# A change to a kernel

A Trainium2 kernel in Tile for eight cores. Each change is traced through the code before it is run; then its result is given, and at the end why.

## The inputs

From the reference program:

~~~python
kernel_name = 'mk_pixart_seq_d1_seqx_r4_846424'
~~~

The reference program's inputs, by name, type and shape, before any split over the cores:

~~~text
x: bfloat16 [32, 256, 256]
cond_1024: bfloat16 [32, 256]
ctx_1024: bfloat16 [32, 256, 256]
L0_xcond_W_mod: bfloat16 [256, 1536]
L0_xcond_b_mod: bfloat16 [1536]
L0_xcond_W_qkv: bfloat16 [256, 768]
L0_xcond_b_qkv: bfloat16 [768]
L0_xcond_W_proj: bfloat16 [256, 256]
L0_xcond_b_proj: bfloat16 [256]
L0_xcond_W_qc: bfloat16 [256, 256]
L0_xcond_b_qc: bfloat16 [256]
L0_xcond_W_kvc: bfloat16 [256, 512]
L0_xcond_b_kvc: bfloat16 [512]
L0_xcond_W_cproj: bfloat16 [256, 256]
L0_xcond_b_cproj: bfloat16 [256]
L0_xcond_W_mlp1: bfloat16 [256, 1024]
L0_xcond_b_mlp1: bfloat16 [1024]
L0_xcond_W_mlp2: bfloat16 [1024, 256]
L0_xcond_b_mlp2: bfloat16 [256]
~~~

## The kernel

This version passes the check below. Lines that stand in the diff are not repeated here, as marked.

~~~python
import numpy as np
from concourse import bass, mybir
from concourse.kernels.custom_comms.mesh import tile_mesh_allgather_device
BF = mybir.dt.bfloat16
F32 = mybir.dt.float32
ACT = mybir.ActivationFunctionType
ALU = mybir.AluOpType
ET = mybir.EngineType
LN_EPS = 1e-6
NB = 4
EXP_SET = "natural_log_exp_and_others"
GELU_SET = "gelu_apprx_tanh_and_others"
P = "L0_xcond_"
def input_shard_spec():
    s = ("core_a", "core_b", "hbm")
    return {"x": (s, None, None), "ctx_1024": (s, None, None), "cond_1024": (s, None)}
class Kern:
    def __init__(self, tc, ins, outs):
        self.tc, self.nc, self.ins, self.out = tc, tc.nc, ins, outs[0]
    def w(self, name):
        return self.ins[P + name]
    def load_w(self, eng, name, cols=None):
        src = self.w(name)
        K, N = src.shape
        k = K // 128
        t = self.const.tile([128, k, N], BF, name="sb_" + name)
        eng.dma_start(out=t[:], in_=src.rearrange("(k p) n -> p k n", p=128))
        return t
    def setup(self):
        nc, tc, ins = self.nc, self.tc, self.ins
        c = self.const
        nc.scalar.preload_act_table_set(EXP_SET)
        self.ident = c.tile([128, 128], BF, name="ident")
        nc.gpsimd.memset(self.ident[:], 1.0)
        nc.gpsimd.affine_select(out=self.ident[:], in_=self.ident[:], pattern=[[-1, 128]], compare_op=ALU.is_equal, fill=0.0,
                                base=0, channel_multiplier=1)
        self.warm = c.tile([128, 512], BF, name="warm")
        nc.vector.memset(self.warm[:], 0.0)
        self.mhalf = c.tile([128, 2], F32, name="mhalf")
        nc.vector.memset(self.mhalf[:], -0.5)
        self.epsc = c.tile([128, 1], F32, name="epsc")
        nc.vector.memset(self.epsc[:], LN_EPS)
        self.ones = c.tile([1, 256], BF, name="ones")
        nc.vector.memset(self.ones[:], 1.0)
        mk = c.tile([128, 4, 2, 16], BF, name="mk_src")
        nc.vector.memset(mk[:], 0.0)
        nc.vector.memset(mk[:, :, 0, :], 1.0)
        self.mk = mk
        x, ctx, wmod = ins["x"], ins["ctx_1024"], self.w("W_mod")
        x0 = c.tile([128, 1, 2, 256], BF, name="x0")
        xr = c.tile([128, NB - 1, 2, 256], BF, name="xr")
        c0 = c.tile([128, 1, 2, 256], BF, name="c0")
        cr = c.tile([128, NB - 1, 2, 256], BF, name="cr")
        self.x = [x0[:, 0]] + [xr[:, b] for b in range(NB - 1)]
        self.ctx = [c0[:, 0]] + [cr[:, b] for b in range(NB - 1)]
        def tok(src, lo, hi):
            return src[lo:hi].rearrange("b (t p) h -> p b t h", p=128)
        nc.sync.dma_start(out=x0[:], in_=tok(x, 0, 1))
        self.cond = c.tile([2 * NB, 128], BF, name="cond")
# ... lines 60 to 92 stand in the diff
        for b in range(NB):
            for a in ("s", "c"):
                t = c.tile([128, 2, 16, 17], BF, name=f"vx{a}{b}")
                nc.gpsimd.memset(t[:, :, :, 16:17], 1.0)
                self.vx[a, b] = t
        self.R = c.tile([128, 2 * NB, 2, 2, 8], F32, name="Rall")
    def masks(self):
        nc, c = self.nc, self.const
        prod = c.tile([128, 128], F32, name="mk_prod")
        nc.vector.tensor_tensor(out=prod[:], in0=self.ident[:], in1=self.mk[:].rearrange("p a b c -> p (a b c)"), op=ALU.mult)
# ... lines 103 to 128 stand in the diff
        nc.tensor.transpose(ps[:, 0, 0:12], self.rowsB[:], self.ident[0:12, 0:12])
        self.b1 = c.tile([128, 8], F32, name="b1")
        self.bv = c.tile([128, 4], BF, name="bv")
        nc.vector.tensor_copy(out=self.bv[:], in_=ps[:, 0, 0:4])
        nc.vector.tensor_copy(out=self.b1[:], in_=ps[:, 0, 4:12])
# ... lines 134 to 140 stand in the diff
                                 rhs=self.scT[:, :, k], start=k == 0, stop=k == 1)
        t = c.tile([128, 4, NB], F32, name=f"mod{which}")
        o = base // 128
        nc.vector.tensor_tensor(out=t[:], in0=ps[:, 0:4 * NB].rearrange("p (i b) -> p i b", b=NB),
# ... lines 145 to 200 stand in the diff
            nc.scalar.activation(out=rs[:], in_=rs[:], func=ACT.Exp, scale=-0.5)
        else:
            nc.gpsimd.tensor_scalar(out=rs[:], in0=mv[:, :, 1], scalar1=LN_EPS, scalar2=None, op0=ALU.add)
            nc.gpsimd.tensor_tensor(out=rs[:], in0=rs[:], in1=self.mhalf[:], op=ALU.pow)
# ... lines 205 to 211 stand in the diff
        nc = self.nc
        ps = self.ps.tile([128, 2, 256], BF, name="pT", tag="ot")
        for f in range(2):
            for t in range(2):
                nc.tensor.transpose(ps[:, f, t * 128:(t + 1) * 128], src[:, t, f * 128:(f + 1) * 128], self.ident[:])
        o = self.wk.tile([128, 2, 256], BF, name=name, tag=name, bufs=bufs)
        if mod is None:
            nc.vector.tensor_copy(out=o[:], in_=ps[:])
        else:
            m = self.mod[mod]
            for f in range(2):
# ... lines 223 to 257 stand in the diff
        par, j = divmod(r, 4)
        return f, par, j
    def scores(self, key, i0, widths):
        nc = self.nc
# ... lines 262 to 268 stand in the diff
                i += 1
        for kb in range(2):
            for i in where:
                f, par, j = self.head_id(i)
                nc.tensor.matmul(where[i][:, kb * 256:(kb + 1) * 256],
# ... lines 274 to 280 stand in the diff
    def av(self, key, f):
        nc = self.nc
        a, b = key
        o = self.ps.tile([128, 2, 8, 17], F32, name="po", tag="ot")
        for i in range(8 * f, 8 * f + 8):
            _, par, j = self.head_id(i)
            hl = 2 * j + par
            pt = self.pt.pop((key, i))
            for t in range(2):
                for kb in range(2):
                    nc.tensor.matmul(o[:, t, hl, :], lhsT=pt[:, kb * 256 + t * 128:kb * 256 + t * 128 + 128],
                                     rhs=self.vx[key][:, kb, f * 8 + hl, :], start=kb == 0, stop=kb == 1)
        r = self.R[:, (0 if a == "s" else NB) + b, f]
        nc.vector.reciprocal(out=r, in_=o[:, :, :, 16])
        if f == 0:
            self.at[key] = self.wk.tile([128, 2, 256], BF, name="at", tag="at", bufs=3)
        nc.vector.tensor_tensor(out=self.at[key][:, :, f * 128:(f + 1) * 128].rearrange("p t (h d) -> p t h d", d=16),
                                in0=o[:, :, :, 0:16], in1=r.unsqueeze(3).to_broadcast([128, 2, 8, 16]), op=ALU.mult)
    def proj(self, key, nm):
        nc = self.nc
        a, b = key
        W = self.Wpg[b] if a == "s" else self.Wcproj
        src = self.T["at" + a, b]
# ... lines 304 to 318 stand in the diff
        w = 4 // n
# ... lines 320 to 326 stand in the diff
            for i, b in enumerate(bs):
                for k in range(2):
                    nc.tensor.matmul(pv[:, mi, i, :], lhsT=self.W1[:, k, m * 128:(m + 1) * 128], rhs=self.T["x2", b][:, k, :],
                                     start=k == 0, stop=k == 1)
# ... lines 331 to 388 stand in the diff
                last = (a, b) == ("c", NB - 1)
                pr = start[a, b] + (6 if a == "s" else 10)
# ... lines 391 to 417 stand in the diff
            self.simulate(tasks, order, gate_at, load)
# ... lines 419 to 431 stand in the diff
        def ready(d):
            r = 0.0
            for nm in d["deps"]:
                if nm not in fin:
# ... lines 436 to 467 stand in the diff
                        i += 1
                        n += 1
                continue
            best, cand = None, []
            for d in pend:
# ... lines 473 to 480 stand in the diff
            if best is None:
                nxt = [r for r in cand if r > t] + ([tr] if tr is not None else [])
# ... lines 483 to 508 stand in the diff
def kernel(tc, ins, outs):
    nc = tc.nc
# ... lines 511 to 517 stand in the diff
        tile_mesh_allgather_device(tc, every[:], K.y[:].rearrange("p b t h -> p (b t h)"), "R p f -> S p R f",
                                   replica_groups=[list(range(8))])
        ov = outs[0].rearrange("(r b) (t p) h -> p r b t h", r=8, p=128)
        for r in range(8):
            nc.sync.dma_start(out=ov[:, r], in_=every[:, r, :].rearrange("p (b t h) -> p b t h", b=NB, t=2))
~~~

## The check

Each version is built for the chip and then run in the instruction-level simulator with its race detector on. The run must end, and the outputs must be finite and agree with the reference within bounds. A version can fail by a data race, a semaphore race, a deadlock, NaN or inf, wrong values, a read of memory that it has not written, or a refusal by the build. The simulator fills memory that was never written with NaN and refuses most reads of bytes that still belong to an earlier tile. Tile gives a tile its slot at its first write; tiles of one tag take their slots in the order in which the code first writes them, while other ready work may be reordered; a deadlock over slots is found when the kernel is built.

## Change 1, to the kernel above

~~~diff
--- before.py
+++ after.py
@@ -60,33 +60,34 @@
         nc.scalar.dma_start(out=self.cond[:], in_=ins["cond_1024"].rearrange("b (k c) -> (b k) c", c=128))
         self.Wmod = c.tile([128, 2, 1536], BF, name="Wmod")
         nc.sync.dma_start(out=self.Wmod[:, :, 0:512], in_=wmod[:, 0:512].rearrange("(k p) n -> p k n", p=128))
-        self.rowsA = c.tile([12, 128], BF, name="rowsA")
-        nc.scalar.dma_start(out=self.rowsA[:], in_=self.w("b_mod").rearrange("(r c) -> r c", c=128))
+        self.rowsA = c.tile([16, 128], BF, name="rowsA")
+        nc.scalar.dma_start(out=self.rowsA[0:12, :], in_=self.w("b_mod").rearrange("(r c) -> r c", c=128))
+        nc.scalar.dma_start(out=self.rowsA[12:14, :], in_=self.w("b_qkv")[0:256].rearrange("(r c) -> r c", c=128))
+        nc.sync.dma_start(out=self.rowsA[14:16, :], in_=self.w("b_qc").rearrange("(r c) -> r c", c=128))
         self.Wqkv = self.load_w(nc.sync, "W_qkv")
         self.brow = {}
         def row(eng, n, lo, hi):
             t = c.tile([1, hi - lo], BF, name=f"row_{n}{lo}")
             eng.dma_start(out=t[:], in_=self.w(n)[lo:hi].unsqueeze(0))
             self.brow[n, lo] = t
-        row(nc.scalar, "b_qkv", 0, 256)
         nc.sync.dma_start(out=xr[:], in_=tok(x, 1, NB))
         nc.sync.dma_start(out=self.Wmod[:, :, 512:1536], in_=wmod[:, 512:1536].rearrange("(k p) n -> p k n", p=128))
         self.rowsB = c.tile([12, 128], BF, name="rowsB")
         row(nc.sync, "b_mod", 512, 768)
+        row(nc.sync, "b_mod", 1280, 1536)
         row(nc.sync, "b_proj", 0, 256)
         nc.sync.dma_start(out=self.rowsB[0:2, :], in_=self.w("b_qkv")[512:768].rearrange("(r c) -> r c", c=128))
         nc.sync.dma_start(out=self.rowsB[2:4, :], in_=self.w("b_kvc")[256:512].rearrange("(r c) -> r c", c=128))
         nc.sync.dma_start(out=self.rowsB[4:12, :], in_=self.w("b_mlp1").rearrange("(r c) -> r c", c=128))
         self.Wproj = self.load_w(nc.sync, "W_proj")
-        row(nc.sync, "b_qc", 0, 256)
         self.Wqc = self.load_w(nc.sync, "W_qc")
         nc.sync.dma_start(out=c0[:], in_=tok(ctx, 0, 1))
         self.Wkvc = self.load_w(nc.sync, "W_kvc")
         self.Wcproj = self.load_w(nc.sync, "W_cproj")
         row(nc.sync, "b_cproj", 0, 256)
+        self.b2 = c.tile([NB, 256], BF, name="b2")
+        nc.sync.dma_start(out=self.b2[:], in_=self.w("b_mlp2")[:].partition_broadcast(NB))
         nc.sync.dma_start(out=cr[:], in_=tok(ctx, 1, NB))
-        row(nc.sync, "b_mod", 1280, 1536)
-        row(nc.sync, "b_mlp2", 0, 256)
         self.W1 = self.load_w(nc.sync, "W_mlp1")
         self.W2 = self.load_w(nc.sync, "W_mlp2")
         self.vx = {}
@@ -103,26 +104,24 @@
         self.mask = c.tile([128, 2], F32, name="mask")
         nc.vector.reduce_sum(out=self.mask[:, 0:1], in_=prod[:], axis=mybir.AxisListType.X)
         nc.vector.tensor_scalar(out=self.mask[:, 1:2], in0=self.mask[:, 0:1], scalar1=-1.0, scalar2=1.0, op0=ALU.mult, op1=ALU.add)
-        self.sel = c.tile([NB, NB, 128], BF, name="sel")
-        nc.vector.tensor_copy(out=self.sel[:], in_=self.ident[0:NB, 0:NB].unsqueeze(2).to_broadcast([NB, NB, 128]))
     def warm_up(self, n):
-        ps = self.ps.tile([128, 512], F32, name="pw", tag="ot")
+        ps = self.ps.tile([128, 256], F32, name="pw", tag="ot")
         for _ in range(n):
-            self.nc.tensor.matmul(ps[:], lhsT=self.warm[:, 0:128], rhs=self.warm[:], start=True, stop=True)
+            self.nc.tensor.matmul(ps[:], lhsT=self.warm[:, 0:128], rhs=self.warm[:, 0:256], start=True, stop=True)
     def silu(self):
         nc, c = self.nc, self.const
         ps = self.ps.tile([128, 2, 256], BF, name="psl", tag="ot")
         cT = ps[:, 0, 0:2 * NB]
         nc.tensor.transpose(cT, self.cond[:], self.ident[0:2 * NB, 0:2 * NB])
-        nc.tensor.transpose(ps[:, 0, 16:28], self.rowsA[:], self.ident[0:12, 0:12])
+        nc.tensor.transpose(ps[:, 0, 16:32], self.rowsA[:], self.ident[0:16, 0:16])
         e = c.tile([128, 2 * NB], F32, name="sl_e")
         nc.scalar.activation(out=e[:], in_=cT, func=ACT.Exp, scale=-1.0)
         nc.vector.tensor_scalar(out=e[:], in0=e[:], scalar1=1.0, scalar2=None, op0=ALU.add)
         nc.vector.reciprocal(out=e[:], in_=e[:])
         self.scT = c.tile([128, NB, 2], BF, name="scT")
         nc.vector.tensor_tensor(out=self.scT[:].rearrange("p b k -> p (b k)"), in0=cT, in1=e[:], op=ALU.mult)
-        self.bA = c.tile([128, 12], F32, name="bA")
-        nc.vector.tensor_copy(out=self.bA[:], in_=ps[:, 0, 16:28])
+        self.bA = c.tile([128, 16], F32, name="bA")
+        nc.vector.tensor_copy(out=self.bA[:], in_=ps[:, 0, 16:32])
     def bias_T(self):
         nc, c = self.nc, self.const
         ps = self.ps.tile([128, 2, 256], BF, name="pbT", tag="ot")
@@ -134,7 +133,7 @@
     def mod_cols(self, which):
         nc, c = self.nc, self.const
         base = 0 if which == 0 else 768
-        ps = self.ps.tile([128, 512], F32, name="pmod", tag="ot")
+        ps = self.ps.tile([128, 256], F32, name="pmod", tag="ot")
         for i in range(4):
             for k in range(2):
                 nc.tensor.matmul(ps[:, i * NB:(i + 1) * NB], lhsT=self.Wmod[:, k, base + i * 128: base + (i + 1) * 128],
@@ -145,56 +144,70 @@
                                 in1=self.bA[:, o:o + 4].unsqueeze(2).to_broadcast([128, 4, NB]), op=ALU.add)
         nc.vector.tensor_scalar(out=t[:, 2:4, :], in0=t[:, 2:4, :], scalar1=1.0, scalar2=None, op0=ALU.add)
         self.mod[which] = t
-    def gate_bc(self, which, b):
-        nc = self.nc
-        lo = 512 if which == 0 else 1280
-        ps = self.ps.tile([128, 512], F32, name="pg", tag="ot")
-        for k in range(2):
-            nc.tensor.matmul(ps[:, 0:256], lhsT=self.scT[:, b, k:k + 1].to_broadcast([128, 128]), rhs=self.Wmod[:, k, lo:lo + 256],
-                             start=k == 0, stop=False)
-        nc.tensor.matmul(ps[:, 0:256], lhsT=self.ones[:, 0:128], rhs=self.brow["b_mod", lo][:], start=False, stop=True)
-        if which == 0:
-            wg = self.const.tile([128, 2, 256], BF, name=f"Wpg{b}")
-            nc.vector.tensor_tensor(out=wg[:], in0=self.Wproj[:], in1=ps[:, 0:256].unsqueeze(1).to_broadcast([128, 2, 256]), op=ALU.mult)
-            self.Wpg[b] = wg
-        else:
-            t = self.const.tile([128, 256], F32, name=f"gate{b}")
-            nc.vector.tensor_copy(out=t[:], in_=ps[:, 0:256])
-            self.gate[b] = t
-    def beff_row(self, a):
-        nc, c = self.nc, self.const
-        W, n, col = (self.Wproj, NB, 0) if a == "s" else (self.Wcproj, 1, 2)
-        ps = self.ps.tile([128, 512], F32, name="pbe", tag="ot")
-        for k in range(2):
-            nc.tensor.matmul(ps[0:n, 0:256], lhsT=self.bv[:, col + k:col + k + 1].to_broadcast([128, n]), rhs=W[:, k, :],
-                             start=k == 0, stop=False)
-        nc.tensor.matmul(ps[0:n, 0:256], lhsT=self.ones[:, 0:n], rhs=self.brow["b_proj" if a == "s" else "b_cproj", 0][:],
-                         start=False, stop=True)
-        t = c.tile([n, 256], BF, name=f"beff{a}")
-        if a == "s":
-            for k in range(2):
-                nc.tensor.matmul(ps[0:n, 256:512], lhsT=self.scT[:, :, k], rhs=self.Wmod[:, k, 512:768], start=k == 0, stop=False)
-            nc.tensor.matmul(ps[0:n, 256:512], lhsT=self.ones[:, 0:n], rhs=self.brow["b_mod", 512][:], start=False, stop=True)
-            g = c.tile([n, 256], F32, name="gateS")
-            nc.vector.tensor_copy(out=g[:], in_=ps[0:n, 256:512])
-            nc.vector.tensor_tensor(out=t[:], in0=ps[0:n, 0:256], in1=g[:], op=ALU.mult)
-        else:
-            nc.vector.tensor_copy(out=t[:], in_=ps[0:n, 0:256])
-        self.beff[a] = t
-    def ln_stats(self, src, key):
+    def rows_to_all(self, src, n, name):
+        d = self.tc.dram_tile([n, src.shape[-1]], BF, name="d_" + name)
+        self.nc.sync.dma_start(out=d[:], in_=src)
+        return d
+    def all_row(self, d, r, name):
+        t = self.const.tile([128, d.shape[-1]], BF, name=name)
+        self.nc.sync.dma_start(out=t[:], in_=d[r].partition_broadcast(128))
+        return t
+    def row_mm(self, name, n, terms, bias):
+        ps = self.ps.tile([n, 256], F32, name=name, tag="ot")
+        for i, (l, r) in enumerate(terms):
+            self.nc.tensor.matmul(ps[:], lhsT=l, rhs=r, start=i == 0, stop=False)
+        self.nc.tensor.matmul(ps[:], lhsT=self.ones[:, 0:n], rhs=bias, start=False, stop=True)
+        return ps
+    def gate_rows(self):
+        nc, c = self.nc, self.const
+        self.rows0 = c.tile([NB, 2, 256], BF, name="rows0")
+        self.g0f = c.tile([NB, 256], F32, name="g0f")
+        ps = self.row_mm("pg", NB, [(self.scT[:, :, k], self.Wmod[:, k, 512:768]) for k in range(2)], self.brow["b_mod", 512][:])
+        nc.vector.tensor_copy(out=self.g0f[:], in_=ps[:])
+        nc.gpsimd.tensor_copy(out=self.rows0[:, 0, :], in_=self.g0f[:])
+    def gate_rows2(self):
+        nc, rows = self.nc, self.rows0
+        ps = self.row_mm("pbe", NB, [(self.bv[:, k:k + 1].to_broadcast([128, NB]), self.Wproj[:, k, :]) for k in range(2)],
+                         self.brow["b_proj", 0][:])
+        nc.vector.tensor_tensor(out=rows[:, 1, :], in0=ps[:], in1=self.g0f[:], op=ALU.mult)
+        d = self.rows_to_all(rows[:].rearrange("n a c -> n (a c)"), NB, "rows0")
+        self.grow = [self.all_row(d, b, f"grow{b}") for b in range(NB)]
+    def gate_apply(self, b):
+        nc = self.nc
+        g = self.grow[b]
+        wg = self.wk.tile([128, 2, 256], BF, name="Wpg", tag="Wpg", bufs=2)
+        nc.gpsimd.tensor_tensor(out=wg[:], in0=self.Wproj[:], in1=g[:, 0:256].unsqueeze(1).to_broadcast([128, 2, 256]), op=ALU.mult)
+        xb = self.wk.tile([128, 2, 256], F32, name="xb", tag="xb", bufs=2)
+        nc.gpsimd.tensor_tensor(out=xb[:], in0=self.x[b], in1=g[:, 256:512].unsqueeze(1).to_broadcast([128, 2, 256]), op=ALU.add)
+        self.Wpg[b], self.xb[b] = wg, xb
+    def cross_rows(self):
+        nc, c = self.nc, self.const
+        ps = self.row_mm("pbe", 1, [(self.bv[:, 2 + k:3 + k], self.Wcproj[:, k, :]) for k in range(2)], self.brow["b_cproj", 0][:])
+        r = c.tile([1, 256], BF, name="rowc")
+        nc.vector.tensor_copy(out=r[:], in_=ps[:])
+        self.beffc = self.all_row(self.rows_to_all(r[:], 1, "rowc"), 0, "beffc")
+    def mlp_rows(self):
+        nc, c = self.nc, self.const
+        ps = self.row_mm("pg", NB, [(self.scT[:, :, k], self.Wmod[:, k, 1280:1536]) for k in range(2)], self.brow["b_mod", 1280][:])
+        rows = c.tile([NB, 2, 256], BF, name="rows1")
+        nc.vector.tensor_copy(out=rows[:, 0, :], in_=ps[:])
+        nc.gpsimd.tensor_tensor(out=rows[:, 1, :], in0=self.b2[:], in1=rows[:, 0, :], op=ALU.mult)
+        d = self.rows_to_all(rows[:].rearrange("n a c -> n (a c)"), NB, "rows1")
+        self.mrow = [self.all_row(d, b, f"mrow{b}") for b in range(NB)]
+    def ln_stats(self, src, key, ts=(0, 1)):
         nc, wk = self.nc, self.wk
-        st = wk.tile([128, 2, 6], F32, name="st", tag="st", bufs=6)
-        mv = wk.tile([128, 2, 2], F32, name="mv", tag="mv", bufs=6)
-        for t in range(2):
+        if 0 in ts:
+            self.lnst[key] = tuple(wk.tile([128, 2, n], F32, name="ln", tag=f"ln{n}", bufs=6) for n in (6, 2, 1))
+        st, mv, nm = self.lnst[key]
+        for t in ts:
             nc.vector.bn_stats(out=st[:, t, :], in_=src[:, t, :])
-        for t in range(2):
+        for t in ts:
             nc.vector.bn_aggr(out=mv[:, t, :], in_=st[:, t, :])
-        nm = wk.tile([128, 2], F32, name="nm", tag="nm", bufs=6)
-        nc.vector.tensor_scalar(out=nm[:], in0=mv[:, :, 0], scalar1=-1.0, scalar2=None, op0=ALU.mult)
-        self.lnst[key] = mv, nm
+        if 1 in ts:
+            nc.vector.tensor_scalar(out=nm[:, :, 0], in0=mv[:, :, 0], scalar1=-1.0, scalar2=None, op0=ALU.mult)
     def ln_apply(self, src, key, eng=None, rs_eng=None):
         nc, wk = self.nc, self.wk
-        mv, nm = self.lnst[key]
+        _, mv, nm = self.lnst[key]
         rs = wk.tile([128, 2], F32, name="rs", tag="rs", bufs=6)
         if rs_eng is nc.scalar:
             nc.scalar.activation(out=rs[:], in_=mv[:, :, 1], func=ACT.Ln, bias=self.epsc[:])
@@ -205,7 +218,7 @@
         xn = wk.tile([128, 2, 256], BF, name="xn", tag="xn", bufs=6)
         eng = eng or nc.gpsimd
         for t in range(2):
-            eng.tensor_scalar(out=xn[:, t, :], in0=src[:, t, :], scalar1=nm[:, t:t + 1], scalar2=rs[:, t:t + 1],
+            eng.tensor_scalar(out=xn[:, t, :], in0=src[:, t, :], scalar1=nm[:, t, :], scalar2=rs[:, t:t + 1],
                               op0=ALU.add, op1=ALU.mult)
         self.xn[key] = xn
     def transpose_to(self, key, src, name, mod=None, b=None, bufs=3):
@@ -223,35 +236,40 @@
                 nc.vector.tensor_scalar(out=o[:, f, :], in0=ps[:, f, :], scalar1=m[:, 2 + f, b:b + 1], scalar2=m[:, f, b:b + 1],
                                         op0=ALU.mult, op1=ALU.add)
         self.T[key] = o
-    def q_proj(self, key, src, W, col0, brow):
-        nc = self.nc
-        ps = self.ps.tile([128, 512], F32, name="pq", tag="ot")
+    def q_proj(self, key, src, W, col0, bcol):
+        nc = self.nc
+        q = self.q[key] = self.wk.tile([128, 2, 256], BF, name="qT", tag="qT", bufs=3)
+        ps = self.ps.tile([128, 2, 256], F32, name="pq", tag="ot")
         for m in range(2):
             for k in range(2):
-                nc.tensor.matmul(ps[:, m * 256:(m + 1) * 256], lhsT=W[:, k, col0 + m * 128:col0 + (m + 1) * 128], rhs=src[:, k, :],
-                                 start=k == 0, stop=False)
-            nc.tensor.matmul(ps[:, m * 256:(m + 1) * 256], lhsT=brow[:, m * 128:(m + 1) * 128], rhs=self.ones[:], start=False, stop=True)
-        q = self.wk.tile([128, 2, 256], BF, name="qT", tag="qT", bufs=3)
-        (nc.scalar.copy if key == ("s", 0) else nc.vector.tensor_copy)(out=q[:], in_=ps[:].rearrange("p (f n) -> p f n", f=2))
-        self.q[key] = q
+                nc.tensor.matmul(ps[:, m, :], lhsT=W[:, k, col0 + m * 128:col0 + (m + 1) * 128], rhs=src[:, k, :], start=k == 0, stop=k == 1)
+        for m in range(2):
+            b = self.bA[:, bcol + m:bcol + m + 1]
+            if key == ("s", 0):
+                nc.scalar.activation(out=q[:, m, :], in_=ps[:, m, :], func=ACT.Identity, bias=b)
+            else:
+                nc.vector.tensor_scalar(out=q[:, m, :], in0=ps[:, m, :], scalar1=b, scalar2=None, op0=ALU.add)
     def k_proj(self, key, src, W, col0):
         nc = self.nc
+        a = key[0]
+        kz = self.kz[key] = self.wk.tile([128, 2, 512], BF, name="kz", tag="kz" + a, bufs=2 if a == "s" else 4)
         ps = self.ps.tile([128, 512], F32, name="pk", tag="ot")
         for m in range(2):
             for k in range(2):
                 nc.tensor.matmul(ps[:, m * 256:(m + 1) * 256], lhsT=W[:, k, col0 + m * 128:col0 + (m + 1) * 128], rhs=src[:, k, :],
                                  start=k == 0, stop=k == 1)
-        kz = self.wk.tile([128, 2, 512], BF, name="kz", tag="kz" + key[0], bufs=2 if key[0] == "s" else 4)
+        src, eng = ps, nc.vector
+        if a == "c":
+            src, eng = self.wk.tile([128, 512], BF, name="kraw", tag="kraw", bufs=2), nc.gpsimd
+            nc.vector.tensor_copy(out=src[:], in_=ps[:])
         for par in range(2):
-            nc.vector.tensor_scalar(out=kz[:, par, :], in0=ps[:], scalar1=self.mask[:, par:par + 1], scalar2=None, op0=ALU.mult)
-        self.kz[key] = kz
+            eng.tensor_scalar(out=kz[:, par, :], in0=src[:], scalar1=self.mask[:, par:par + 1], scalar2=None, op0=ALU.mult)
     def v_proj(self, key, src, W, col0):
         nc = self.nc
         ps = self.ps.tile([128, 2, 256], F32, name="pv", tag="ot")
         for t in range(2):
             for k in range(2):
-                nc.tensor.matmul(ps[:, t, :], lhsT=src[:, k, t * 128:(t + 1) * 128], rhs=W[:, k, col0:col0 + 256],
-                                 start=k == 0, stop=k == 1)
+                nc.tensor.matmul(ps[:, t, :], lhsT=src[:, k, t * 128:(t + 1) * 128], rhs=W[:, k, col0:col0 + 256], start=k == 0, stop=k == 1)
         nc.vector.tensor_copy(out=self.vx[key][:, :, :, 0:16], in_=ps[:].rearrange("p t (h d) -> p t h d", d=16))
     def head_id(self, i):
         f, r = divmod(i, 8)
@@ -262,7 +280,7 @@
         q, kz = self.q[key], self.kz[key]
         tiles, where, i = [], {}, i0
         for w in widths:
-            ps = self.psc.tile([128, w, 512], F32, name="sc", tag=f"sc{w}", bufs=2 if w == 2 else 1)
+            ps = self.psc.tile([128, w, 512], F32, name="sc", tag="sc")
             tiles.append((ps, i, w))
             for n in range(w):
                 where[i] = ps[:, n]
@@ -274,7 +292,7 @@
                                  lhsT=kz[32 * j:32 * j + 32, par, f * 256 + kb * 128:f * 256 + kb * 128 + 128],
                                  rhs=q[32 * j:32 * j + 32, f, :], start=True, stop=True)
         for ps, i, w in tiles:
-            pt = self.wk.tile([128, w, 512], BF, name="pt", tag=f"pt{w}", bufs=10 if w == 2 else 8)
+            pt = self.wk.tile([128, w, 512], BF, name="pt", tag="pt", bufs=12)
             nc.scalar.activation(out=pt[:], in_=ps[:], func=ACT.Exp, scale=0.25)
             for n in range(w):
                 self.pt[key, i + n] = pt[:, n]
@@ -304,15 +322,19 @@
         ps = self.ps.tile([128, 2, 256], F32, name="pp", tag="ot")
         for t in range(2):
             for k in range(2):
-                nc.tensor.matmul(ps[:, t, :], lhsT=src[:, k, t * 128:(t + 1) * 128], rhs=W[:, k, :], start=k == 0, stop=False)
-            bl = self.sel[:, b, :] if a == "s" else self.ones[:, 0:128]
-            nc.tensor.matmul(ps[:, t, :], lhsT=bl, rhs=self.beff[a][:], start=False, stop=True)
-        res = self.x[b] if a == "s" else self.x1[b][:]
-        o = self.wk.tile([128, 2, 256], F32, name=nm, tag=nm, bufs=4)
-        nc.vector.tensor_tensor(out=o[:], in0=ps[:], in1=res, op=ALU.add)
+                nc.tensor.matmul(ps[:, t, :], lhsT=src[:, k, t * 128:(t + 1) * 128], rhs=W[:, k, :], start=k == 0, stop=k == 1)
+        o = self.wk.tile([128, 2, 256], F32, name=nm, tag=nm, bufs=3 if a == "s" else 2)
         (self.x1 if a == "s" else self.x2)[b] = o
+        nc.vector.tensor_tensor(out=o[:], in0=ps[:], in1=(self.xb if a == "s" else self.x1p)[b][:], op=ALU.add)
         self.ln_stats(o, (nm, b))
         self.ln_apply(o, (nm, b), nc.vector if key == ("c", NB - 1) else None)
+    def resid(self, key, nm):
+        a, b = key
+        o = (self.x1 if a == "s" else self.x2)[b]
+        p = self.wk.tile([128, 2, 256], F32, name=nm + "p", tag=nm + "p", bufs=4)
+        add = self.beffc[:] if a == "s" else self.mrow[b][:, 256:512]
+        self.nc.gpsimd.tensor_tensor(out=p[:], in0=o[:], in1=add.unsqueeze(1).to_broadcast([128, 2, 256]), op=ALU.add)
+        (self.x1p if a == "s" else self.x2p)[b] = p
     def mlp1(self, bs, g):
         nc = self.nc
         n = len(bs)
@@ -320,7 +342,7 @@
         if g == 0:
             for b in bs:
                 self.h[b] = self.wk.tile([128, 8, 256], BF, name="hT", tag="hT", bufs=3)
-        ps = self.psc.tile([128, 2, 512], F32, name="ph", tag="sc2", bufs=2)
+        ps = self.psc.tile([128, 2, 512], F32, name="ph", tag="sc")
         pv = ps[:].rearrange("p a b -> p (a b)").rearrange("p (m i c) -> p m i c", m=w, i=n)
         for mi in range(w):
             m = g * w + mi
@@ -331,58 +353,58 @@
                 nc.scalar.activation(out=self.h[b][:, m, :], in_=pv[:, mi, i, :], func=ACT.Gelu_apprx_tanh, bias=self.b1[:, m:m + 1])
     def mlp2(self, b, t):
         nc = self.nc
-        ps = self.ps.tile([128, 512], F32, name="py", tag="ot")
-        pv = ps[:, 0:256]
+        pv = self.ps.tile([128, 256], F32, name="py", tag="ot")
         for k in range(8):
-            nc.tensor.matmul(pv, lhsT=self.h[b][:, k, t * 128:(t + 1) * 128], rhs=self.W2[:, k, :], start=k == 0, stop=False)
-        nc.tensor.matmul(pv, lhsT=self.ones[:, 0:128], rhs=self.brow["b_mlp2", 0][:], start=False, stop=True)
+            nc.tensor.matmul(pv[:], lhsT=self.h[b][:, k, t * 128:(t + 1) * 128], rhs=self.W2[:, k, :], start=k == 0, stop=k == 7)
         y = self.wk.tile([128, 256], F32, name="y0", tag="y0", bufs=4)
-        nc.vector.tensor_tensor(out=y[:], in0=pv, in1=self.gate[b][:], op=ALU.mult)
-        nc.vector.tensor_tensor(out=self.y[:, b, t, :], in0=y[:], in1=self.x2[b][:, t, :], op=ALU.add)
+        nc.vector.tensor_tensor(out=y[:], in0=pv[:], in1=self.mrow[b][:, 0:256], op=ALU.mult)
+        nc.vector.tensor_tensor(out=self.y[:, b, t, :], in0=y[:], in1=self.x2p[b][:, t, :], op=ALU.add)
     def run(self):
         tc, nc = self.tc, self.nc
-        for n in "mod gate Wpg beff lnst xn T q kz pt at x1 x2 h".split():
+        for n in "mod Wpg xb lnst xn T q kz pt at x1 x1p x2 x2p h".split():
             setattr(self, n, {})
         self.y = self.const.tile([128, NB, 2, 256], BF, name="yout")
         tasks = []
-        def T(name, stages, deps, emit, prio, bank=True):
+        def T(name, stages, deps, emit, prio, bank="ot"):
             tasks.append(dict(name=name, stages=stages, deps=deps, emit=emit, prio=prio, bank=bank))
-        C = 0.47
+        C = 0.512
         order = [("s", 0), ("s", 1), ("s", 2), ("c", 0), ("s", 3), ("c", 1), ("c", 2), ("c", 3)]
         start = {k: i * 16 for i, k in enumerate(order)}
-        load = dict(cond=2600, x0=2300, xr=5800, wmod=3500, wqkv=4700, wmodr=7500, rowsB=7500, wproj=7900, wqc=9800, c0=10200,
-                    wkvc=10900, wcproj=11400, cr=12600, bmod=12600, w1=14200, w2=15700)
-        T("mask", [("DVE", 600)], [], self.masks, -40, False)
-        T("warm", [("PE", 3500)], [], lambda: self.warm_up(8), -39)
+        load = dict(cond=2600, x0=2300, xr=5800, wmod=3500, wqkv=4700, wmodr=7500, rowsB=8800, wproj=8000, wqc=9800, c0=10200,
+                    wkvc=10900, wcproj=11400, cr=12600, w1=14200, w2=15700)
+        T("mask", [("DVE", 600)], [], self.masks, -40, None)
+        T("warm", [("PE", 2900)], [], lambda: self.warm_up(14), -39)
         T("silu", [("PE", 100), ("ACT", 100), ("DVE", 500)], ["cond"], self.silu, -30)
-        T("bT", [("PE", 100), ("DVE", 200)], ["rowsB", "HEAD3"], self.bias_T, 0)
-        T("mod0", [("PE", 600), ("DVE", 250)], ["silu", "wmod"], lambda: self.mod_cols(0), -28)
+        T("bT", [("PE", 100), ("DVE", 200)], ["rowsB", "HEAD4"], self.bias_T, 0)
+        T("mod0", [("PE", 200), ("DVE", 250)], ["silu", "wmod"], lambda: self.mod_cols(0), -28)
         LN, AP = 960, 1900
+        gates = {1: "xT0", 2: "HEAD8", 3: "HEAD32"}
         for b in range(NB):
             pr = start["s", b] - 20
             def lnx(b=b):
                 self.ln_stats(self.x[b], ("x", b))
                 self.ln_apply(self.x[b], ("x", b), *((nc.vector, nc.scalar) if b == 0 else ()))
-            T(f"lnx{b}", [("DVE", LN), ("ACT", 290), ("DVE", 520)] if b == 0 else [("DVE", LN), ("POOL", AP)], ["x0" if b == 0 else "xr"], lnx,
-              pr - (12 if b == 0 else 6), False)
+            T(f"lnx{b}", [("DVE", LN), ("ACT", 290), ("DVE", 520)] if b == 0 else [("DVE", LN), ("POOL", AP)],
+              ["x0"] if b == 0 else ["xr", gates[b]], lnx, pr - (12 if b == 0 else 6), None)
             T(f"xT{b}", [("PE", 512 * C), ("DVE", 640)], [f"lnx{b}", "mod0"], lambda b=b: self.transpose_to(("x", b), self.xn["x", b], "xT", 0, b), pr)
-            T(f"qs{b}", [("PE", 1536 * C), ("ACT", 480) if b == 0 else ("DVE", 600)], [f"xT{b}", "wqkv"],
-              lambda b=b: self.q_proj(("s", b), self.T["x", b], self.Wqkv, 0, self.brow["b_qkv", 0]), pr)
             T(f"ks{b}", [("PE", 1024 * C), ("DVE", 1316)], [f"xT{b}", "wqkv"], lambda b=b: self.k_proj(("s", b), self.T["x", b], self.Wqkv, 256), pr)
+            T(f"qs{b}", [("PE", 1024 * C), ("ACT", 540) if b == 0 else ("DVE", 784)], [f"xT{b}", "wqkv"],
+              lambda b=b: self.q_proj(("s", b), self.T["x", b], self.Wqkv, 0, 12), pr)
             T(f"vs{b}", [("PE", 1024 * C), ("DVE", 600)], [f"xT{b}", "wqkv"], lambda b=b: self.v_proj(("s", b), self.T["x", b], self.Wqkv, 512), pr + 8)
-        T("beffs", [("PE", 1500 * C), ("DVE", 700)], ["bT", "wproj", "wmodr", "silu", "HEAD3"], lambda: self.beff_row("s"), 2)
-        T("beffc", [("PE", 768 * C), ("DVE", 340)], ["bT", "wcproj", "HEAD24"], lambda: self.beff_row("c"), 30)
-        T("mod1", [("PE", 600), ("DVE", 250)], ["silu", "wmodr", "HEAD40"], lambda: self.mod_cols(1), 50)
+        T("grow0", [("PE", 768 * C), ("DVE", 330)], ["wmodr", "silu", "HEAD4"], self.gate_rows, 1)
+        T("grows", [("PE", 768 * C), ("DVE", 340), ("SP", 5000)], ["bT", "wproj", "grow0", "HEAD4"], self.gate_rows2, 1)
+        T("crow", [("PE", 768 * C), ("DVE", 330), ("SP", 5000)], ["bT", "wcproj", "HEAD12"], self.cross_rows, 5)
+        T("mrow", [("PE", 768 * C), ("DVE", 330), ("SP", 7000)], ["wmodr", "silu", "HEAD36"], self.mlp_rows, 31)
+        T("mod1", [("PE", 200), ("DVE", 250)], ["silu", "wmodr", "HEAD40"], lambda: self.mod_cols(1), 50)
         for b in range(NB):
-            T(f"g0{b}", [("PE", 768 * C), ("DVE", 610)], ["silu", "wmodr", "wproj", f"HEAD{start['s', b] + 8}"], lambda b=b: self.gate_bc(0, b), start["s", b] + 6)
-            T(f"g1{b}", [("PE", 768 * C), ("DVE", 340)], ["silu", "bmod", f"HEAD{start['c', b] + 3}"], lambda b=b: self.gate_bc(1, b), start["c", b] + 8)
+            T(f"g0{b}", [("POOL", 2200)], ["grows", f"HEAD{start['s', b] + 8}"], lambda b=b: self.gate_apply(b), start["s", b] + 2, None)
             pr = start["c", b] - 14
             def lnc(b=b):
                 self.ln_stats(self.ctx[b], ("k", b))
                 self.ln_apply(self.ctx[b], ("k", b))
-            T(f"lnc{b}", [("DVE", LN), ("POOL", AP)], ["c0" if b == 0 else "cr", f"HEAD{max(start['c', b] - 30, 0)}"], lnc, pr - 6, False)
+            T(f"lnc{b}", [("DVE", LN), ("POOL", AP)], ["c0" if b == 0 else "cr", f"HEAD{max(start['c', b] - 32, 0)}"], lnc, pr - 6, None)
             T(f"cT{b}", [("PE", 512 * C), ("DVE", 600)], [f"lnc{b}"], lambda b=b: self.transpose_to(("k", b), self.xn["k", b], "cT"), pr)
-            T(f"kc{b}", [("PE", 1024 * C), ("DVE", 1316)], [f"cT{b}", "wkvc"], lambda b=b: self.k_proj(("c", b), self.T["k", b], self.Wkvc, 0), pr)
+            T(f"kc{b}", [("PE", 1024 * C), ("DVE", 600), ("POOL", 2100)], [f"cT{b}", "wkvc"], lambda b=b: self.k_proj(("c", b), self.T["k", b], self.Wkvc, 0), pr)
             T(f"vc{b}", [("PE", 1024 * C), ("DVE", 600)], [f"cT{b}", "wkvc"], lambda b=b: self.v_proj(("c", b), self.T["k", b], self.Wkvc, 256), pr + 4)
         for a in "sc":
             for b in range(NB):
@@ -391,27 +413,29 @@
                 if last:
                     pr = 60
                 for f in range(2):
-                    T(f"av{a}{b}{f}", [("PE", 700), ("DVE", 450)], [f"E{a}{b}{f * 8 + 7}", f"v{a}{b}"], lambda a=a, b=b, f=f: self.av((a, b), f), pr)
-                T(f"aT{a}{b}", [("PE", 512 * C), ("DVE", 600)], [f"av{a}{b}1"], lambda a=a, b=b: self.transpose_to(("at" + a, b), self.at[a, b], "aT"), pr)
+                    T(f"av{a}{b}{f}", [("PE", 840), ("DVE", 500)], [f"E{a}{b}{f * 8 + 7}", f"v{a}{b}"], lambda a=a, b=b, f=f: self.av((a, b), f), pr)
+                T(f"aT{a}{b}", [("PE", 512 * C), ("DVE", 600)], [f"av{a}{b}0", f"av{a}{b}1"],
+                  lambda a=a, b=b: self.transpose_to(("at" + a, b), self.at[a, b], "aT"), pr)
                 nm = "x1" if a == "s" else "x2"
-                T(f"pj{a}{b}", [("PE", 1536 * C), ("DVE", 610 + LN)] + ([("POOL", 850), ("DVE", 640)] if last else [("POOL", AP)]),
-                  [f"aT{a}{b}"] + ([f"g0{b}", "beffs"] if a == "s" else ["beffc", "wcproj"]), lambda a=a, b=b, nm=nm: self.proj((a, b), nm), pr)
+                deps = [f"aT{a}{b}"] + ([f"g0{b}"] if a == "s" else [f"x1p{b}", "wcproj"])
+                T(f"{nm}p{b}", [("POOL", 1250)], [f"pj{a}{b}", "crow" if a == "s" else "mrow"], lambda a=a, b=b, nm=nm: self.resid((a, b), nm), pr + 5, None)
+                T(f"pj{a}{b}", [("PE", 1024 * C), ("DVE", 610), ("DVE", 890)] + ([("POOL", 850), ("DVE", 640)] if last else [("POOL", AP)]),
+                  deps, lambda a=a, b=b, nm=nm: self.proj((a, b), nm), pr)
                 md = None if a == "s" else 1
                 T(f"{nm}T{b}", [("PE", 512 * C), ("DVE", 620)], [f"pj{a}{b}"] + ([] if a == "s" else ["mod1"]),
                   lambda b=b, nm=nm, md=md: self.transpose_to((nm, b), self.xn[nm, b], nm + "T", md, b), pr)
                 if a == "s":
-                    T(f"qc{b}", [("PE", 1536 * C), ("DVE", 600)], [f"x1T{b}", "wqc"],
-                      lambda b=b: self.q_proj(("c", b), self.T["x1", b], self.Wqc, 0, self.brow["b_qc", 0]), pr)
+                    T(f"qc{b}", [("PE", 1024 * C), ("DVE", 784)], [f"x1T{b}", "wqc"], lambda b=b: self.q_proj(("c", b), self.T["x1", b], self.Wqc, 0, 14), pr)
         groups = [((0, 1), 112), ((2,), 128), ((3,), 128)]
         gate_at = {}
         for bs, at in groups:
             ng = 4 if len(bs) == 2 else 2
             for g in range(ng):
-                T(f"m1{bs[0]}_{g}", [("PE", 2048 * C), ("ACT", 4 * 295)], [f"x2T{b}" for b in bs] + [f"HEAD{at}", "w1", "bT"],
-                  lambda bs=bs, g=g: self.mlp1(bs, g), 105 + bs[0], "sc2")
+                T(f"m1{bs[0]}_{g}", [("PE", 2048 * C), ("ACT", 4 * 270)], [f"x2T{b}" for b in bs] + [f"HEAD{at}", "w1", "bT"],
+                  lambda bs=bs, g=g: self.mlp1(bs, g), 105 + bs[0], "sc")
             for b in bs:
                 for t in range(2):
-                    T(f"m2{b}{t}", [("PE", 2304 * C), ("DVE", 670)], [f"m1{bs[0]}_{ng - 1}", f"g1{b}", "w2"], lambda b=b, t=t: self.mlp2(b, t), 108 + b)
+                    T(f"m2{b}{t}", [("PE", 2048 * C), ("DVE", 670)], [f"m1{bs[0]}_{ng - 1}", f"x2p{b}", "w2"], lambda b=b, t=t: self.mlp2(b, t), 108 + b)
             gate_at.setdefault(at, []).append([f"m1{bs[0]}_{g}" for g in range(ng)])
         with tc.manual_schedule(engines={ET.PE, ET.Activation, ET.DVE, ET.Pool}):
             self.setup()
@@ -419,13 +443,12 @@
     def simulate(self, tasks, order, gate_at, load):
         nc = self.nc
         heads = [(k, i) for k in order for i in range(16)]
-        NH, LAT = len(heads), 130
+        NH, LAT = len(heads), 170
         fin = dict(load)
         fin["HEAD0"] = 0
-        eng = dict(PE=0.0, DVE=700.0, POOL=1800.0, ACT=1400.0)
+        eng = dict(PE=0.0, DVE=700.0, POOL=1800.0, ACT=1400.0, SP=0.0)
         n = 0
-        ring = {"ot": [0.0] * 3, "sc2": [0.0] * 2, "sc1": [0.0]}
-        burst = {0: (2, 1), 3: (2,), 5: (2, 1)}
+        ring = {"ot": [0.0] * 2, "sc": [0.0] * 3}
         pend = sorted(tasks, key=lambda d: d["prio"])
         gelu_mode = False
         self.log = log = []
@@ -436,32 +459,29 @@
                     return None
                 r = max(r, fin[nm] + LAT)
             if d["bank"]:
-                r = max(r, min(ring["sc2" if d["bank"] == "sc2" else "ot"]) + LAT)
+                rg = sorted(ring[d["bank"][:2]])
+                r = max(r, rg[0] + LAT)
             return r
         while n < NH or pend:
             t = eng["PE"]
-            fin.setdefault(f"HEAD{n}", t)
-            for m in range(n):
+            for m in range(n + 1):
                 fin.setdefault(f"HEAD{m}", t)
             tr = None
             if n < NH and not (n in gate_at and any(nm not in fin for g in gate_at[n] for nm in g)):
                 (a, b), i = heads[n]
                 if f"q{a}{b}" in fin and f"k{a}{b}" in fin:
-                    tr = max(fin[f"q{a}{b}"], fin[f"k{a}{b}"]) + LAT
-                    for w in burst[i % 8]:
-                        tr = max(tr, min(ring[f"sc{w}"]) + LAT)
+                    tr = max(fin[f"q{a}{b}"], fin[f"k{a}{b}"], sorted(ring["sc"])[1]) + LAT
             if tr is not None and tr <= t + 50:
                 if gelu_mode:
                     nc.scalar.preload_act_table_set(EXP_SET)
                     gelu_mode = False
                     eng["ACT"] += 1300
-                ws = burst[i % 8]
-                self.scores((a, b), i, ws)
-                t = eng["PE"] = max(t, tr) + 108 + 4 * 64 + 108
+                self.scores((a, b), i, (2, 2))
+                t = eng["PE"] = max(t, tr) + 108 + 270 + 108
                 log.append((round(t), f"S{a}{b}:{i}"))
-                for w in ws:
-                    eng["ACT"] = max(eng["ACT"], t + LAT) + 112 + 366 * w
-                    r = ring[f"sc{w}"]
+                for w in (2, 2):
+                    eng["ACT"] = max(eng["ACT"], t + LAT) + 52 + 426 * w
+                    r = ring["sc"]
                     r[r.index(min(r))] = eng["ACT"]
                     for _ in range(w):
                         fin[f"E{a}{b}{i}"] = eng["ACT"]
@@ -473,8 +493,8 @@
                 r = ready(d)
                 if r is None:
                     continue
-                e0 = d["stages"][0][0]
-                if r <= (t if e0 == "PE" else max(t, eng[e0])) + 30:
+                e0 = d["stages"][0][0] if d["stages"] else None
+                if e0 is None or r <= (t if e0 == "PE" else max(t, eng[e0])) + 30:
                     best = d
                     break
                 cand.append(r)
@@ -483,26 +503,32 @@
                 assert nxt, ("stuck", t, n, [d["name"] for d in pend])
                 gap = min(nxt) - t
                 if gap > 300 and min(ring["ot"]) <= t and t > 2000:
-                    self.warm_up(int(gap // 300))
+                    self.warm_up(int(gap // 200))
                 eng["PE"] = min(nxt)
                 continue
             d = best
             pend.remove(d)
+            if not d["stages"]:
+                fin[d["name"]] = max(fin[x] for x in d["deps"])
+                continue
             if d["name"].startswith("m1") and not gelu_mode:
                 nc.scalar.preload_act_table_set(GELU_SET)
                 gelu_mode = True
                 eng["ACT"] = max(eng["ACT"], t) + 1300
+            e = ready(d) - LAT
             d["emit"]()
-            e = max(t, ready(d)) - LAT
+            hold = None
             for g, c in d["stages"]:
-                if not (g == "ACT" and d["name"].startswith("m1")):
+                if g == "ACT" and d["name"].startswith("m1"):
+                    e = eng[g] = max(e + LAT, eng[g] + c)
+                else:
                     e += LAT
                     e = eng[g] = max(e, eng[g]) + c
-                else:
-                    e = eng[g] = max(e + LAT, eng[g] + c)
+                if g != "PE" and hold is None:
+                    hold = e
             if d["bank"]:
-                r = ring["sc2" if d["bank"] == "sc2" else "ot"]
-                r[r.index(min(r))] = e if d["name"][:2] != "pj" else e - 2800
+                r = ring[d["bank"][:2]]
+                r[r.index(min(r))] = e if hold is None else hold
             fin[d["name"]] = e
             log.append((round(t), d["name"]))
         self.est = dict(eng)
@@ -511,7 +537,7 @@
     K = Kern(tc, ins, outs)
     with tc.sbuf_pool(name="const", bufs=1) as const, tc.sbuf_pool(name="wk", bufs=2) as wk:
         K.const, K.wk = const, wk
-        with tc.psum_pool(name="psc", bufs=5) as psc, tc.psum_pool(name="ps", bufs=3) as ps:
+        with tc.psum_pool(name="psc", bufs=3) as psc, tc.psum_pool(name="ps", bufs=2) as ps:
             K.psc, K.ps = psc, ps
             K.run()
         every = const.tile([128, 8, NB * 512], BF, name="every")
~~~

### Trace

1. Hunks in order.
 - Setup: `rowsA` grows to 16 rows by three DMAs; rows `b_qkv` and `b_qc` go; `b2` [4,256] comes; `b_mod` 1280 loads earlier.
 - `sel` goes; warm-up tile is [128,256]; `silu` transposes 16 rows into `ps[:, 0, 16:32]`, `bA` has 16 columns.
 - `gate_bc`/`beff_row` become row matmuls, a DRAM bounce and 128-way broadcast reads (`grow`, `beffc`, `mrow`), plus `gate_apply`.
 - LN statistics are kept as a triple, tags `ln6`, `ln2`, `ln1`.
 - `q_proj` adds bias at evacuation; cross `k_proj` goes through `kraw` and GpSimd.
 - Scores use one tag `sc`; `pt` has 12 buffers. `proj` adds `xb`/`x1p`; `resid` makes `x1p`/`x2p`; `x1` 3, `x2` 2 buffers.
 - `mlp2` multiplies by `mrow` and adds `x2p`.
 - Tasks, gates, the `simulate` model and the PSUM pools (3 and 2) change.

2. PSUM space. `sc` is [128,2,512] F32 = 4096 B = two banks, three buffers: six. `ot` at most 2048 B, two buffers: two. Total eight banks, exactly what the chip has. `po` is 272*4 = 1088 B. It fits.

3. Is `bA` right? `b_mod` is 1536/128 = 12 rows at 0:12, `b_qkv[0:256]` is rows 12:14, `b_qc` rows 14:16. All 16 are written before the transpose with `ident[0:16, 0:16]`. The output is 16 bf16 elements at byte 32, an even run on a word boundary, so the pairwise writing described in the Trainium skill's PSUM page does no harm. `q_proj` reads columns 12+m and 14+m. `mod_cols` still reads 0:4 and 6:10. Values close.

4. Algebra of the folded biases. Self: `x1 = ps + xb`, with `xb = x + (bv·Wproj + b_proj)*g` from `rows[:, 1, :]`, and `Wpg = Wproj*g`. Cross: `x1p = x1 + beffc`, then plus `Wcproj` product. MLP: `y = pv*g + x2 + b2*g`, where `mrow[:, 256:512]` is `b2*g`. Each equals the old sum; only bf16 rounding of g and of the bias rows is new, and the old `Wpg` and `beff` were bf16 too.

5. Who writes the new names first? `grow` is set in `grows`, and `g0{b}` lists it. `beffc` comes from `crow`, `mrow` from `mrow`; `x1p` and `x2p` tasks list those. `pj` for c lists `x1p{b}`, `m2` lists `x2p{b}`. `rows0[:, 0]` is written by GpSimd from `g0f` and `rows[:, 1]` by DVE before the DMA reads the tile. `b2` is filled by DMA. The DRAM bounce goes through `dram_tile`, so a write-then-read edge follows from a tracked tile; its definition is not printed.

6. Operand legality. GpSimd reads only SBUF: `Wproj`, `x`, `grow`, `g0f`, `kraw`, `b2`, `x1`, `mrow` among others. `kraw` is copied out of PSUM by DVE first, so the rule against GpSimd in PSUM is kept. DVE ops take one PSUM tensor at most. `Identity` on ScalarE is filler in every table set according to the Trainium skill's ScalarE page. No cast happens in a DMA: all BF to BF.

7. Accumulation flags. In `q_proj`, m=0 ends (`stop=k == 1`) before m=1 starts in the same bank; clearing the bits later does not touch data. `row_mm` starts once and ends with the ones row. Scores: heads i0..i0+3 have j = 0..3, each in its own bank `ps[:, n]`, so different row tiles never share a bank within a burst.

8. SBUF is near the limit, so bytes. Const: constants and inputs through `cond` about 10508; `Wmod` 6144, `rowsA` 256, `Wqkv` 3072, four rows 2048, `rowsB` 256, the next four weights 5120, `b2` 512, `W1`+`W2` 8192, `vx` 8704, `R` 1024, mask 520, small ones 280, `rows0`+`g0f` 2048, `grow` 4096, `rowc`+`beffc` 1024, `rows1` 1024, `mrow` 4096, `yout` 4096, `every` 32768: about 95788.
 Work: `pt` 24576, `hT` 12288, five transposed tags 15360, `xn` 6144, `kz` 12288, `qT`+`at` 6144, `y0` 4096, `Wpg`+`xb` 6144, `x1`+`x2` 10240, `x1p`+`x2p` 16384, `kraw` 2048, LN about 960 padded to 32 B: 116672.
 Sum near 212576 with padding, against 224−16, about 208 KiB or about 212,800 B. It fits by about 250 B. Anything that the gather helper allocates is not visible.

9. Slot deadlock over `kzs` (2 buffers). `ks2` reuses the slot of `ks0`, free after heads 0..15. `lnx2` waits for `HEAD8`, then 960 DVE and 1900 Pool, then `xT2` near 900: with latencies over 4 µs in the model, while a burst of four heads costs ACT 2*(52+852) = 1808. Two more bursts pass, so n reaches 16 first. `ks3` sits behind `HEAD32`, when s1 is wholly emitted. `kzc` has four buffers for four batches. No cycle there.

10. `qT` (3 buffers). The sequence is about qs0, qs1, qs2, qc0, qs3, qc1. `qs3` needs s1 finished, n at least 32: given by `HEAD32`. `qc1` needs s2 finished, n at least 48; it follows av, aT, pj and x1T of s1 after head 31, roughly 8 µs or four to five bursts from n about 36, so n is about 52. Margin is small but present.

11. `pt` (12 buffers, 24 heads). Tile 12 belongs to heads 24..25 and waits for `av` of s0, f=0. PE can still emit up to the burst at 28, where the fourth waiting `sc` tile would block. `avs00` has prio 6 and needs E7 and `vs0` (prio -12). Ahead of it stand about ten short tasks, 3.6 µs of PE and 8 to 10 µs by the two `ot` slots and DVE, against 12.6 µs to head 28. In the steady state PE has about 5300 free per 16 heads and tasks need at most 5086. It holds by the estimate, not by a guard.

12. `x1` (3): pj s3 reuses x1[0], released by `x1p0`, emitted around head 40; pj s3 comes after head 80. `x2` (2): pj c2 comes after head 112, `x2p0` follows pj c0 near 75. `Wpg`/`xb` (2): `g02` is gated at `HEAD40`, after pj s0; `g03` at `HEAD72`, after pj s1. All precede in program order.

13. The planner. n moves in fours, so 112 and 128 are met exactly; `HEAD` keys are set for `range(n + 1)`. Banks are "ot", "sc" or None, matching `d["bank"][:2]`. `gates[b]` is evaluated only for b > 0. The gate at 112 needs m10, whose chain ends in pj c1 with no later head. No stuck state.

14. Weighing: no certain fault. What remains is the SBUF total some 250 B under the limit and the `pt`/`ot` cycle, which is only estimated away. The riskiest new access is the broadcast read of the DRAM row, closed by `d` being a tile written by `dma_start(out=d[:], in_=src)`. The forecast is a pass, with a slot deadlock as the likeliest alternative and a space refusal next.

Verdict before the run: it passes the check (chance of passing: 64 in 100).

### Result

The version passed the check.

## Why change 1 passed

A near version deadlocked:

~~~text
concourse.bass_interp.DeadlockException: Deadlock detected!
Tile x1_995 (needed by I-996, InstTensorTensor from kernel.py::324) is waiting for a slot of tag 'x1' (without tag= or offset=, a tile's tag is its name) of pool 'wk' (bufs=2); all of that tag's slots are held by x1_642, x1_829.
Tile pq_1034 (needed by I-1035, InstMatmult from kernel.py::241) is waiting for a slot of tag 'ot' of pool 'ps' (bufs=2); all of that tag's slots are held by pk_1012, pp_990.
If the tiles on a line above must be live at the same time, raise bufs= for their tag or give some of them another tag.
[cut]
~~~

From that version to this one (the hunks that bear on the fault; 2 others are left out):

~~~diff
--- before.py
+++ after.py
@@ -185,4 +187,6 @@
         nc.vector.tensor_copy(out=r[:], in_=ps[:])
         self.beffc = self.all_row(self.rows_to_all(r[:], 1, "rowc"), 0, "beffc")
+    def mlp_rows(self):
+        nc, c = self.nc, self.const
         ps = self.row_mm("pg", NB, [(self.scT[:, :, k], self.Wmod[:, k, 1280:1536]) for k in range(2)], self.brow["b_mod", 1280][:])
         rows = c.tile([NB, 2, 256], BF, name="rows1")
@@ -320,5 +324,5 @@
             for k in range(2):
                 nc.tensor.matmul(ps[:, t, :], lhsT=src[:, k, t * 128:(t + 1) * 128], rhs=W[:, k, :], start=k == 0, stop=k == 1)
-        o = self.wk.tile([128, 2, 256], F32, name=nm, tag=nm, bufs=2)
+        o = self.wk.tile([128, 2, 256], F32, name=nm, tag=nm, bufs=3 if a == "s" else 2)
         (self.x1 if a == "s" else self.x2)[b] = o
         nc.vector.tensor_tensor(out=o[:], in0=ps[:], in1=(self.xb if a == "s" else self.x1p)[b][:], op=ALU.add)
@@ -388,6 +392,8 @@
               lambda b=b: self.q_proj(("s", b), self.T["x", b], self.Wqkv, 0, 12), pr)
             T(f"vs{b}", [("PE", 1024 * C), ("DVE", 600)], [f"xT{b}", "wqkv"], lambda b=b: self.v_proj(("s", b), self.T["x", b], self.Wqkv, 512), pr + 8)
-        T("grows", [("PE", 1536 * C), ("DVE", 700), ("SP", 7000)], ["bT", "wproj", "wmodr", "silu", "HEAD4"], self.gate_rows, 1, "ot2")
-        T("crows", [("PE", 1536 * C), ("DVE", 700), ("SP", 7000)], ["bT", "wcproj", "wmodr", "silu", "HEAD16"], self.cross_rows, 13, "ot2")
+        T("grow0", [("PE", 768 * C), ("DVE", 330)], ["wmodr", "silu", "HEAD4"], self.gate_rows, 1)
+        T("grows", [("PE", 768 * C), ("DVE", 340), ("SP", 5000)], ["bT", "wproj", "grow0", "HEAD4"], self.gate_rows2, 1)
+        T("crow", [("PE", 768 * C), ("DVE", 330), ("SP", 5000)], ["bT", "wcproj", "HEAD12"], self.cross_rows, 5)
+        T("mrow", [("PE", 768 * C), ("DVE", 330), ("SP", 7000)], ["wmodr", "silu", "HEAD36"], self.mlp_rows, 31)
         T("mod1", [("PE", 200), ("DVE", 250)], ["silu", "wmodr", "HEAD40"], lambda: self.mod_cols(1), 50)
         for b in range(NB):
@@ -413,5 +419,5 @@
                 nm = "x1" if a == "s" else "x2"
                 deps = [f"aT{a}{b}"] + ([f"g0{b}"] if a == "s" else [f"x1p{b}", "wcproj"])
-                T(f"{nm}p{b}", [("POOL", 1250)], [f"pj{a}{b}", "crows"], lambda a=a, b=b, nm=nm: self.resid((a, b), nm), pr + 5, None)
+                T(f"{nm}p{b}", [("POOL", 1250)], [f"pj{a}{b}", "crow" if a == "s" else "mrow"], lambda a=a, b=b, nm=nm: self.resid((a, b), nm), pr + 5, None)
                 T(f"pj{a}{b}", [("PE", 1024 * C), ("DVE", 610), ("DVE", 890)] + ([("POOL", 850), ("DVE", 640)] if last else [("POOL", AP)]),
                   deps, lambda a=a, b=b, nm=nm: self.proj((a, b), nm), pr)
@@ -455,5 +461,5 @@
             if d["bank"]:
                 rg = sorted(ring[d["bank"][:2]])
-                r = max(r, rg[1 if d["bank"] == "ot2" else 0] + LAT)
+                r = max(r, rg[0] + LAT)
             return r
         while n < NH or pend:
~~~

The place where the near version stopped is the third `x1` tile. `proj` allocates `o`, and the DVE add that evacuates `pp` makes its first write. `x1[0]` is released only after `resid` reads it, because GpSimd's `x1p` add is its last listed reader. With two slots, the add of pj s2 cannot run until `x1p0` has finished. Here `bufs=3 if a == "s" else 2` gives pj s2 a free slot, and the first reuse falls to pj s3, after head 80.

The near run shows what this prevents. I-996's tile `x1_995` waited while `x1_642` and `x1_829` held both slots. DVE therefore never evacuated `pp_990`. `pk_1012` kept the other `ot` slot, and `pq_1034` could not start.

The message as printed does not name the reader that kept the holders; it was likely the `x1p` add, whose task waited for `"crows"`. That one task did both row products, was gated at `HEAD16` and was marked `"ot2"`, so the planner also asked for `rg[1]`, both `ot` slots free. Now `crow` is alone, gated at `HEAD12` with priority 5, and needs one slot; `mrow` is separate. Which edit alone would suffice: not run.

The deciding rule comes from the check's statement of Tile and from the way Tile releases a tile: a tile takes its slot at its first write, and a slot frees only when its earlier tile's accessors finish.

On a chip. No chip run of this version is shown, and a pass in the simulator leaves that open.

The trace in hindsight. Step 12 decided it: `x1` has three slots, pj s3 reuses the first after head 80, and `x1p0` comes before. Its head numbers for `x1p0` and pj c0, and "All precede in program order", are planner estimates; no printed dependency makes pj s3 wait for `x1p0`.
Step 11, "tasks need at most 5086": that figure is one self batch (recount 5088: 6656 * 0.512 + 1680); the four row tasks, 393 each, `mod1` and the MLP tasks are outside it, so it is no maximum.
Step 14 named the SBUF total, the `pt`/`ot` cycle and the DRAM row as the risks, and left out `x1`, where the near version broke.
Steps 9 and 10 are also estimates. Step 8 recounts to 212576, and the pass settles its space doubt as well as the slot doubts.

To carry over. When a planner delays the task that last reads a rotating tile, compare its emission point with the first write that reuses the slot, counting `bufs`, and check whether a PSUM evacuation on an in-order engine sits behind that write.
